# Filler matmuls on the tensor engine around the start of the token phase

A Trainium2 kernel in raw Bass, reviewed for correctness before it was run.

## The reference

~~~python
import numpy as np
import jax
import jax.numpy as jnp
def _softmax(x, axis=-1):
    return jax.nn.softmax(x, axis=axis)
def _gelu(x):
    return jax.nn.gelu(x, approximate=True)
def _silu(x):
    return jax.nn.silu(x)
def _sigmoid(x):
    return jax.nn.sigmoid(x)
def _layernorm(x, axis=-1, eps=1e-05):
    m = jnp.mean(x, axis=axis, keepdims=True)
    v = jnp.var(x, axis=axis, keepdims=True)
    return (x - m) / jnp.sqrt(v + eps)
def _scatter_add(tgt, idx, src, axis=0):
    return tgt.at[idx].add(src)
def _segment_sum(src, seg, n):
    return jax.ops.segment_sum(src, seg, n)
kernel_name = 'mk_metaformer_d1_conv_nchw128_r2_fd9990'
def setup_inputs(seed: int=0):
    np.random.seed(seed)
    _w = jnp.asarray
    def _rec_inputs():
        import jax
        import jax.numpy as jnp
        _gk = jax.random.key(seed)
        x = -0.0001142 + 0.9999 * jax.random.normal(jax.random.fold_in(_gk, 1), (16, 64, 36, 100), jnp.float32)
        return x
    x = _rec_inputs()
    def _L0_conv_setup():
        import jax, jax.numpy as jnp
        import numpy as np
        B, C, H, W = (16, 64, 36, 100)
        K, PAD = (9, 4)
        def conv1d(x, w):
            return jax.lax.conv_general_dilated(x, w, window_strides=(1,), padding=[(PAD, PAD)], dimension_numbers=('NCH', 'OIH', 'NCH'))
        def sweep_fwd(seq, w):
            def step(carry, row):
                new = row + jax.nn.relu(conv1d(carry, w))
                return (new, new)
            _, out = jax.lax.scan(step, seq[0], seq[1:])
            return jnp.concatenate([seq[:1], out], axis=0)
        def sweep_bwd(seq, w):
            rev = seq[::-1]
            def step(carry, row):
                new = row + jax.nn.relu(conv1d(carry, w))
                return (new, new)
            _, out = jax.lax.scan(step, rev[0], rev[1:-1])
            return jnp.concatenate([seq[:1], out[::-1], seq[-1:]], axis=0)
        key = jax.random.key(seed)
        kx, kd, ku, kr, kl = jax.random.split(key, 5)
        s = 0.03
        return {'x': jax.random.normal(kx, (B, C, H, W), jnp.float32), 'w_d': jax.random.normal(kd, (C, C, 1, K), jnp.float32) * s, 'w_u': jax.random.normal(ku, (C, C, 1, K), jnp.float32) * s, 'w_r': jax.random.normal(kr, (C, C, K, 1), jnp.float32) * s, 'w_l': jax.random.normal(kl, (C, C, K, 1), jnp.float32) * s}
    _L0_conv_all = _L0_conv_setup()
    _L0_conv_in = {k: v for k, v in _L0_conv_all.items() if k in ('w_d', 'w_u', 'w_r', 'w_l')}
    del _L0_conv_all
    def _L0_ffn_setup():
        import jax, jax.numpy as jnp
        import numpy as np
        B, N, D, C, E, K = (8, 4096, 64, 64, 8, 2)
        key = jax.random.key(seed)
        k0, k1, k2 = jax.random.split(key, 3)
        x = jax.random.normal(k0, (B, N, D), dtype=jnp.float32)
        router_w = jax.random.normal(k1, (D, E), dtype=jnp.float32) * 0.05
        router_b = jnp.zeros((E,), dtype=jnp.float32)
        expert_w = jax.random.normal(k2, (E, D, C), dtype=jnp.float32) * (1.0 / np.sqrt(D))
        expert_b = jnp.zeros((E, C), dtype=jnp.float32)
        return {'x': x, 'router_w': router_w, 'router_b': router_b, 'expert_w': expert_w, 'expert_b': expert_b}
    _L0_ffn_all = _L0_ffn_setup()
    _L0_ffn_in = {k: v for k, v in _L0_ffn_all.items() if k in ('router_w', 'router_b', 'expert_w', 'expert_b')}
    del _L0_ffn_all
    return {'x': x, 'L0_conv_w_d': _L0_conv_in['w_d'], 'L0_conv_w_u': _L0_conv_in['w_u'], 'L0_conv_w_r': _L0_conv_in['w_r'], 'L0_conv_w_l': _L0_conv_in['w_l'], 'L0_ffn_router_w': _L0_ffn_in['router_w'], 'L0_ffn_router_b': _L0_ffn_in['router_b'], 'L0_ffn_expert_w': _L0_ffn_in['expert_w'], 'L0_ffn_expert_b': _L0_ffn_in['expert_b']}
def reference(x, L0_conv_w_d, L0_conv_w_u, L0_conv_w_r, L0_conv_w_l, L0_ffn_router_w, L0_ffn_router_b, L0_ffn_expert_w, L0_ffn_expert_b):
    import jax
    import jax.numpy as jnp
    def _L0_conv_ref(x, w_d, w_u, w_r, w_l):
        import jax, jax.numpy as jnp
        import numpy as np
        B, C, H, W = (16, 64, 36, 100)
        K, PAD = (9, 4)
        def conv1d(x, w):
            return jax.lax.conv_general_dilated(x, w, window_strides=(1,), padding=[(PAD, PAD)], dimension_numbers=('NCH', 'OIH', 'NCH'))
        def sweep_fwd(seq, w):
            def step(carry, row):
                new = row + jax.nn.relu(conv1d(carry, w))
                return (new, new)
            _, out = jax.lax.scan(step, seq[0], seq[1:])
            return jnp.concatenate([seq[:1], out], axis=0)
        def sweep_bwd(seq, w):
            rev = seq[::-1]
            def step(carry, row):
                new = row + jax.nn.relu(conv1d(carry, w))
                return (new, new)
            _, out = jax.lax.scan(step, rev[0], rev[1:-1])
            return jnp.concatenate([seq[:1], out[::-1], seq[-1:]], axis=0)
        wd = w_d[:, :, 0, :]
        wu = w_u[:, :, 0, :]
        wr = w_r[:, :, :, 0]
        wl = w_l[:, :, :, 0]
        rows = jnp.transpose(x, (2, 0, 1, 3))
        rows = sweep_fwd(rows, wd)
        rows = sweep_bwd(rows, wu)
        x = jnp.transpose(rows, (1, 2, 0, 3))
        cols = jnp.transpose(x, (3, 0, 1, 2))
        cols = sweep_fwd(cols, wr)
        cols = sweep_bwd(cols, wl)
        return jnp.transpose(cols, (1, 2, 3, 0))
    def _L0_ffn_ref(x, router_w, router_b, expert_w, expert_b):
        import jax, jax.numpy as jnp
        import numpy as np
        B, N, D, C, E, K = (8, 4096, 64, 64, 8, 2)
        router_probs = jax.nn.softmax(x @ router_w + router_b, axis=-1)
        top_p, top_i = jax.lax.top_k(router_probs, K)
        top_p = top_p / jnp.sum(top_p, axis=-1, keepdims=True)
        expert_out = jnp.einsum('bnd,edc->bnec', x, expert_w) + expert_b
        gathered = jnp.take_along_axis(expert_out, top_i[..., None], axis=2)
        return jnp.einsum('bnk,bnkc->bnc', top_p, gathered)
    def _gn(v, G=32, eps=1e-05):
        B_, C_, H_, W_ = v.shape
        g = v.reshape(B_, G, C_ // G, H_, W_)
        m = jnp.mean(g, axis=(2, 3, 4), keepdims=True)
        s = jnp.var(g, axis=(2, 3, 4), keepdims=True)
        return ((g - m) / jnp.sqrt(s + eps)).reshape(v.shape)
    def _ln_c(v, eps=1e-06):
        m = jnp.mean(v, axis=1, keepdims=True)
        s = jnp.var(v, axis=1, keepdims=True)
        return (v - m) / jnp.sqrt(s + eps)
    def _ln_t(v, eps=1e-05):
        m = jnp.mean(v, axis=-1, keepdims=True)
        s = jnp.var(v, axis=-1, keepdims=True)
        return (v - m) / jnp.sqrt(s + eps)
    def _to_tokens(v):
        B_, C_, H_, W_ = v.shape
        return v.reshape(B_, C_, H_ * W_).transpose(0, 2, 1)
    def _from_tokens(t, like):
        B_, C_, H_, W_ = like.shape
        return t.transpose(0, 2, 1).reshape(B_, C_, H_, W_)
    x = x + _L0_conv_ref(_ln_c(x), L0_conv_w_d, L0_conv_w_u, L0_conv_w_r, L0_conv_w_l)
    t = _to_tokens(x)
    t = t + _L0_ffn_ref(_ln_t(t), L0_ffn_router_w, L0_ffn_router_b, L0_ffn_expert_w, L0_ffn_expert_b)
    x = _from_tokens(t, x)
    return x
_drawn_inputs = setup_inputs
def setup_inputs(seed=0):
    import zlib
    import numpy as np
    out = dict(_drawn_inputs(seed))
    spreads = {'L0_ffn_router_b': (0.0, 0.1), 'L0_ffn_expert_b': (0.0, 0.368)}
    factors = {}
    for name, (base, spread) in spreads.items():
        noise = np.random.default_rng([zlib.crc32(name.encode()), seed]).standard_normal(out[name].shape)
        drawn = base * np.exp(spread * noise) if base else spread * noise
        out[name] = jnp.asarray(drawn.astype(out[name].dtype))
    for name, factor in factors.items():
        out[name] = (out[name] * factor).astype(out[name].dtype)
    return out
~~~

## The kernel before

This version passed the check below.

Parts that the change does not touch are left out, as marked.

~~~python
from contextlib import ExitStack
import concourse.bass as bass
from concourse import mybir
F32 = mybir.dt.float32
F32R = mybir.dt.float32r
ALU = mybir.AluOpType
ACT = mybir.ActivationFunctionType
AX = mybir.AxisListType
def metaformer_kernel(nc, x, w_d, w_u, w_r, w_l, router_w, router_b, expert_w, expert_b, out):
    B, C, H, W = x.shape
    TAPS = w_d.shape[-1]
    E = expert_w.shape[0]
    P = 2 * C
    HP, WP = H // 2, W // 2
    SH = TAPS // 2 + 1
    SHIFTS = [0, -1, 1, -2, 2]
    TAPE = TAPS + 1
    G = 2
    BG = B // G
    REG = B * W
    NV, NH = BG * WP, HP * BG
    CH = 4
    BC = B // CH
    NC = REG // CH
    TN = 128
    TILES = -(-REG // TN)
    TAIL = REG - (TILES - 1) * TN
    NG = TILES * 2
    BIG = 1.0e30
    ctx = ExitStack()
    with ctx:
        def sb(name, shape, dt=F32):
            return ctx.enter_context(nc.sbuf_tensor(name, shape, dt))
        def sem(name):
            return ctx.enter_context(nc.semaphore(name))
# ... lines 36 to 42 left out
        NPAD = BG * (WP + 2)
        carry = parts[:, 4 * nwv:4 * nwv + 2 * G * NPAD].rearrange("p (l g b w) -> p l g b w", l=2, g=G, b=BG)
        tok = parts[:, :].rearrange("p (s l n) -> p s l n", s=2, l=2)
        NSM = NG * E
        scratch = sb("scratch", [P, 2 * E * P + 6 * NSM])
# ... lines 48 to 56 left out
        more = sb("more", [P, E * P])
        x_parts = sb("x_parts", [P, 2, 2, NC], F32R)
        sq_parts = parts[:, 2 * 2 * REG - 2 * 2 * NC:].rearrange("p (b l n) -> p b l n", b=2, l=2)
        gated = [scratch[:, 0:E * P], scratch[:, E * P:2 * E * P], late[:, 0:E * P], more[:, :]]
        gated = [g.rearrange("p (e m) -> p e m", e=E) for g in gated]
        early = act_buf[:, (HP - 8) * REG:(HP - 8) * REG + 3 * 4 * NC].rearrange("p (k b n) -> p k b n", k=3, b=4)
        kbuf = sb("kbuf", [P, G, HP, BG])
        sq = sb("sq", [P, 2, NC])
        lnv = sb("lnv", [P, 2, NC])
        rstd = sb("rstd", [P, 2, NC])
        ident = sb("ident", [P, P])
        mean_w = sb("mean_w", [P, P])
        center_w = sb("center_w", [P, P])
        mean_r = sb("mean_r", [P, P], F32R)
        center_r = sb("center_r", [P, P], F32R)
        eps_c = sb("eps_c", [P, 3])
# ... lines 73 to 78 left out
        twin = [ctx.enter_context(nc.psum_tensor(f"twin{i}", [P, 2, 512], F32)) for i in range(4)]
        banks = [twin[i // 2][:, i % 2] for i in range(8)]
        CONV = [0, 1]
        CEN, VAR = [2, 3], [4, 5]
        TLN = [4, 5]
        LOG, SUM = 6, 7
        PREP = [6, 7]
        FILL_D, FILL_V = [0, 1, 2, 3], [4, 5, 7, 4]
        ACT_TILES = (2, 4, 5, 6, 7, 8, 9, 10)
        TERMS = [(0, 0), (0, 1), (1, 0)]
        LAG = 2
        SEQ = 2 * TILES
        QUAD = 4
        GROUPS = -(-TILES // QUAD)
# ... lines 93 to 104 left out
        SMN = 17
        GAP_STEP = 8
        EX_STEP = 12
        STEP_AT = [(7, 0), (7, 1), (7, 2), (8, 0), (8, 1), (8, 2), (9, 0), (9, 1), (9, 2), (10, 0), (10, 1), (10, 2),
                   (11, 0), (11, 1), (11, 2), (12, 0), (12, 1)]
        LOGITS_AT = (4, 5, 5, 6)
        EXP_TILE = STEP_AT[GAP_STEP - 1][0] + 1
# ... lines 112 to 210 left out
        def _(pool):
# ... lines 212 to 216 left out
            def split_x(slot, c, n, b):
                m = n - 2 * CH
                src = x_in[:, slot, c * BC:(c + 1) * BC].rearrange("p b w -> p (b w)")
                pool.wait_ge(s_d, n - 1)
                nc.gpsimd.tensor_tensor(x_parts[:, b, 0], src, zero.to_broadcast([P, NC]), ALU.add).then_inc(s_xp, 1)
                pool.wait_ge(s_xp, 2 * m + 1)
                nc.gpsimd.tensor_tensor(x_parts[:, b, 1], src, x_parts[:, b, 0].bitcast(F32), ALU.subtract).then_inc(s_xp, 1)
# ... lines 224 to 237 left out
            def region(j, slot, ahead, visit):
                for p in range(TILES):
                    if ahead is not None and p in (6, 8, 10, 12):
                        if p == 6:
                            pool.wait_ge(s_x[slot], 32 * (HP // 2 + visit))
                        residual(ahead, slot, p // 2 - 3)
                    if j is not None:
                        pair_sums(j, slot, p)
            for g in range(G):
# ... lines 247 to 256 left out
        NCST = 4 + E + 3 + 1
        @block.scalar
        def _(act):
# ... lines 260 to 262 left out
            def square(n, b):
                act.wait_ge(s_d, n + 1)
                for dst in (sq_parts[:, b, 0], sq[:, b]):
                    act.activation(dst, banks[CEN[b]][:, 0:NC], ACT.Square).then_inc(s_sqa, 1)
            def inv_std(n, b):
                act.wait_ge(s_v, n + 1)
                act.wait_ge(s_xn, n + 1)
                act.activation(lnv[:, b], banks[VAR[b]][:, 0:NC], ACT.Ln, bias=eps_c[:, 0:1]).then_inc(s_ln, 1)
                act.wait_ge(s_ln, n + 1)
                act.activation(rstd[:, b], lnv[:, b], ACT.Exp, scale=-0.5).then_inc(s_r, 1)
            act.wait_ge(s_cst, NCST)
            for k in range(2 * CH + 2):
                if k < 2 * CH:
                    act.wait_ge(s_d, k + 1)
                    act.activation(early[:, 0, k % 4], banks[k % 4][:, 0:NC], ACT.Square).then_inc(s_sq, 1)
                if k >= 2:
                    act.wait_ge(s_v, k - 1)
                    if k >= 6:
                        act.wait_ge(s_xn, k - 3)
                    act.activation(early[:, 1, (k - 2) % 4], banks[4 + (k - 2) % 4][:, 0:NC], ACT.Ln,
                                   bias=eps_c[:, 0:1]).then_inc(s_ln, 1)
                    act.wait_ge(s_ln, k - 1)
# ... lines 285 to 308 left out
            with act.Fori(0, (HP - 2) // 2) as i:
                for u in range(2):
                    down_pair(2 * i + u, True)
            down_pair(HP - 2, False)
            for g in range(G):
# ... lines 314 to 347 left out
            def norm_square(j, c, bank=None):
                act.wait_ge(s_d2, CH * j + c + 1)
                src = banks[TLN[c % 2] if bank is None else bank]
                act.activation(sq[:, c % 2], src[:, 0:NC], ACT.Square).then_inc(s_sq2, 1)
            def norm_std(j, c, bank=None):
                n = CH * j + c
                src = banks[TLN[1 - c % 2] if bank is None else bank]
                act.wait_ge(s_v2, n + 1)
                act.activation(lnv[:, c % 2], src[:, 0:NC], ACT.Ln, bias=eps_c[:, 1:2]).then_inc(s_ln2, 1)
                act.wait_ge(s_ln2, n + 1)
                act.activation(rstd[:, c % 2], lnv[:, c % 2], ACT.Exp, scale=-0.5).then_inc(s_r2, 1)
            def first_part(j, slot, c, bank=None):
                xn = banks[TLN[c % 2] if bank is None else bank]
                act.wait_ge(s_xn2, CH * j + c + 1)
                if c == 0 and later(j - 1):
                    act.wait_ge(s_p, TILES * (j - 1))
                act.activation(tok[:, slot, 0, c * NC:(c + 1) * NC], xn[:, 0:NC], ACT.Identity, bias=1.0).then_inc(s_th, 1)
            def exponential(j):
                act.wait_ge(s_sm, SMN * j + GAP_STEP)
# ... lines 367 to 377 left out
            def region(j, slot, now, ahead):
                for p in range(TILES):
                    if now is not None and p == EXP_TILE:
                        exponential(now)
                    if now is not None and j is not None:
                        if p in (0, 2, 4):
                            first_part(now, 1 - slot, p // 2 + 1)
                        if p in (0, 2):
                            norm_square(now, p // 2 + 2)
                        if p in (1, 3):
                            norm_std(now, (p + 3) // 2)
                    if ahead is not None:
                        if p == 9:
                            norm_square(ahead, 0)
# ... lines 392 to 396 left out
                        if p == 12:
                            norm_std(ahead, 1)
                    if j is not None and p in ACT_TILES:
                        gate_odd(j, slot, p)
            norm_square(0, 0, FILL_D[0])
# ... lines 402 to 417 left out
        def _(dve):
# ... lines 419 to 448 left out
            dve.wait_ge(s_cst, NCST)
            nc.vector.tensor_copy(mean_r[:, :], mean_w[:, :]).then_inc(s_cr, 1)
            nc.vector.tensor_copy(center_r[:, :], center_w[:, :]).then_inc(s_cr, 1)
            def normalise_rows(n, b, j, c, centred=None, inv=None):
                if centred is None:
                    centred, inv = banks[CEN[b]][:, 0:NC], rstd[:, b]
                dve.wait_ge(s_r, n + 1)
                for q in range(2):
# ... lines 457 to 463 left out
            for k in range(2 * CH):
                normalise_rows(k, k % 4, k // CH, k % CH, banks[k % 4][:, 0:NC], early[:, 2, k % 4])
            dve.wait_ge(s_wraw_h, 4 * 16)
            space_taps(2)
# ... lines 468 to 505 left out
            def down_pair(i, before, norm):
                for m in range(CH):
                    def between():
                        if norm:
                            n = CH * i + m + 1
                            dve.wait_ge(s_sqa, 2 * n)
                            nc.vector.tensor_tensor(sq_parts[:, m % 2, 1], sq[:, m % 2],
                                                    sq_parts[:, m % 2, 0].bitcast(F32), ALU.subtract).then_inc(s_sqb, 1)
                        if m == 0 and before:
                            normalise_rows(CH * (i + 1) + CH - 1, 1, i + 1, CH - 1)
                        if m > 0 and norm:
                            normalise_rows(CH * (i + 2) + m - 1, (m - 1) % 2, i + 2, m - 1)
                    down_step(2 * i + 1 + m // G, m % G, between)
            down_pair(0, False, True)
            down_pair(1, True, True)
            with dve.Fori(1, (HP - 2) // 2) as i:
                for u in range(2):
                    down_pair(2 * i + u, True, True)
            down_pair(HP - 2, True, False)
            for g in range(G):
                down_step(H - 1, g, lambda: None)
# ... lines 527 to 543 left out
            PM = 2 * G
# ... lines 545 to 587 left out
            def normalise(j, c, bank=None):
                n = CH * j + c
                xn = banks[TLN[c % 2] if bank is None else bank][:, 0:NC]
                dve.wait_ge(s_r2, n + 1)
                nc.vector.tensor_tensor(xn, xn, rstd[:, c % 2], ALU.mult).then_inc(s_xn2, 1)
            def second_part(j, slot, c, bank=None):
                xn = banks[TLN[c % 2] if bank is None else bank]
                dve.wait_ge(s_th, CH * j + c + 1)
                span = slice(c * NC, (c + 1) * NC)
                nc.vector.scalar_tensor_tensor(tok[:, slot, 1, span], xn[:, 0:NC], 1.0, tok[:, slot, 0, span].bitcast(F32),
                                               ALU.add, ALU.subtract).then_inc(s_tl, 1)
            def spread(v):
# ... lines 600 to 647 left out
                nc.vector.tensor_tensor(dst, src, scl, ALU.mult).then_inc(s_g, 1)
            def add_out(j, g):
                lo, hi = g * QUAD, min((g + 1) * QUAD, TILES)
                width, off = (QUAD * TN, 0) if hi < TILES else (TAIL, TN - TAIL)
                dst = flat(j)[:, lo * TN:lo * TN + width]
                dve.wait_ge(s_y, TILES * j + hi)
                nc.vector.tensor_tensor(dst, banks[SUM][:, off:off + width], dst, ALU.add).then_inc(s_o, 1)
            def add_behind(j, p):
                for g in range(GROUPS):
                    end = min((g + 1) * QUAD, TILES) - 1 + LAG
                    if end == p:
                        add_out(j, g)
                    elif end == TILES + p and later(j):
                        add_out(j - 1, g)
            def region(j, slot, now, ahead):
                for p in range(TILES):
                    if now is not None and j is not None and p in (0, 2, 4):
                        normalise(now, p // 2 + 1)
                    if ahead is not None and p == 11:
                        normalise(ahead, 0)
                    for part in range(3):
                        if j is not None:
                            if part == 2:
                                add_behind(j, p)
                            elif part == 0:
                                gate_tile(j, slot, p)
                        if now is not None:
                            softmax(now, 1 - slot, (p, part))
                    if now is not None and j is not None and p in (0, 2, 4):
                        second_part(now, 1 - slot, p // 2 + 1)
                    if ahead is not None and p == 11:
                        second_part(ahead, slot, 0)
            for c in range(CH):
                normalise(0, c, FILL_D[c])
                second_part(0, 0, c, FILL_D[c])
            region(None, 1, 0, 1)
            region(0, 0, 1, 2)
            with dve.Fori(1, HP // 2 - 1) as i:
                region(2 * i - 1, 1, 2 * i, 2 * i + 1)
                region(2 * i, 0, 2 * i + 1, 2 * i + 2)
            region(HP - 3, 1, HP - 2, HP - 1)
            region(HP - 2, 0, HP - 1, None)
            region(HP - 1, 1, None, None)
            for g in range(GROUPS):
                if min((g + 1) * QUAD, TILES) - 1 + LAG >= TILES:
                    add_out(HP - 1, g)
        @block.tensor
        def _(pe):
            mm = nc.tensor.matmul
            def center(n, b):
                pe.wait_ge(s_xn, n + 1)
                pe.wait_ge(s_xp, 2 * (n - 2 * CH + 1))
                for l in range(2):
                    last = mm(banks[CEN[b]][:, 0:NC], center_r[:, :], x_parts[:, b, l], start=l == 0, stop=l == 1)
                last.then_inc(s_d, 1)
            def variance(n, b):
                pe.wait_ge(s_sqb, n - 2 * CH + 1)
                for l in range(2):
                    last = mm(banks[VAR[b]][:, 0:NC], mean_r[:, :], sq_parts[:, b, l], start=l == 0, stop=l == 1)
                last.then_inc(s_v, 1)
            pe.wait_ge(s_id, 1)
            pe.wait_ge(s_cst, NCST)
            for k in range(2 * CH + 1):
                if k < 2 * CH:
                    if k % CH == 0:
                        pe.wait_ge(s_x[k // CH], 32)
                    if k >= 4:
                        pe.wait_ge(s_xn, k - 1)
                    c = k % CH
                    mm(banks[k % 4][:, 0:NC], center_w[:, :],
                       x_in[:, k // CH, c * BC:(c + 1) * BC].rearrange("p b w -> p (b w)"),
                       start=True, stop=True).then_inc(s_d, 1)
                if k >= 1:
                    pe.wait_ge(s_sq, k)
                    mm(banks[4 + (k - 1) % 4][:, 0:NC], mean_w[:, :], early[:, 0, (k - 1) % 4],
                       start=True, stop=True).then_inc(s_v, 1)
            pe.wait_ge(s_xn, 2 + 2 * CH)
            for n in range(8):
                k = n // 2
                shifts = list(enumerate(SHIFTS))[0:4] if n % 2 == 0 else list(enumerate(SHIFTS))[4:SH]
                pe.wait_ge(s_tape, 2 * k + 2)
                for si, s in shifts:
                    t = 2 * s + TAPS // 2
                    taps = tape[:, k, t:t + 2].rearrange("p a c -> p (a c)")
                    last = nc.tensor.transpose(banks[n][:, (si % 4) * P:(si % 4 + 1) * P], taps, ident[:, :])
                last.then_inc(s_wt, 1)
            pe.wait_ge(s_eraw, 6 * 16)
            pe.wait_ge(s_wh, 8)
            pe.wait_ge(s_wv, 4)
            mm(banks[PREP[0]][:, 0:E * C], mean_w[:, :], ew[:, 0:E * C], start=True, stop=True)
            mm(banks[PREP[1]][:, 0:E], mean_w[:, :], ew[:, E * C:], start=True, stop=True).then_inc(s_cmean, 1)
            def row_step(t, k, g, middle=lambda: None):
                acc = banks[CONV[g]][:, 0:NV].rearrange("p (b w) -> p b w", b=BG)
                def taps(wpart, cpart, first, final):
                    for si, s in enumerate(SHIFTS):
                        lo, hi = (max(0, -s), min(WP, WP - s)) if abs(s) != 1 else (0, WP)
                        last = mm(acc[:, :, lo:hi], vw[:, k, wpart, si], carry[:, cpart, g, :, lo + s + 1:hi + s + 1],
                                  start=first and si == 0, stop=final and si == SH - 1)
                    return last
                pe.wait_ge(s_h[g], t)
                taps(0, 0, True, False)
                taps(1, 0, False, False)
                middle()
                pe.wait_ge(s_l[g], t)
                taps(0, 1, False, True).then_inc(s_mm[g], 1)
            def down_pair(i, before, norm):
                for m in range(CH):
                    n = CH * (i + 2) + m
                    def middle():
                        if m > 0 and norm or m == 0 and before:
                            variance(n - 1, (m - 1) % 2)
                    row_step(2 * i + 1 + m // G, 0, m % G, middle)
                    if norm:
                        center(n, m % 2)
            pe.wait_ge(s_cr, 2)
            down_pair(0, False, True)
            down_pair(1, True, True)
            with pe.Fori(2, HP - 2) as i:
                down_pair(i, True, True)
            down_pair(HP - 2, True, False)
            for g in range(G):
                row_step(H - 1, 0, g)
            with pe.Fori(H, 2 * H - 2) as t:
                for g in range(G):
                    row_step(t, 1, g)
            def col_step(u, k):
                for g in range(G):
                    pe.wait_ge(s_k[g], u)
                    for si, s in enumerate(SHIFTS):
                        lo, hi = max(0, -s), min(HP, HP - s)
                        last = mm(banks[CONV[g]][:, lo * BG:hi * BG], hw[:, k, si],
                                  kbuf[:, g, lo + s:hi + s].rearrange("p j b -> p (j b)"),
                                  start=si == 0, stop=si == SH - 1)
                    last.then_inc(s_hm[g], 1)
            with pe.Fori(1, W) as u:
                col_step(u, 0)
            with pe.Fori(W, 2 * W - 2) as u:
                col_step(u, 1)
            def center_tokens(j, c, bank=None):
                n = CH * j + c
                pe.wait_ge(s_t, n + 1)
                if bank is None:
                    pe.wait_ge(s_ln2, n)
                dst = banks[TLN[c % 2] if bank is None else bank]
                mm(dst[:, 0:NC], center_w[:, :], cols[:, j, c * BC:(c + 1) * BC].rearrange("p b w -> p (b w)"),
                   start=True, stop=True).then_inc(s_d2, 1)
            def variance_tokens(j, c, bank=None):
                n = CH * j + c
                pe.wait_ge(s_sq2, n + 1)
                if bank is None:
                    pe.wait_ge(s_tl, n)
                dst = banks[TLN[1 - c % 2] if bank is None else bank]
                mm(dst[:, 0:NC], mean_w[:, :], sq[:, c % 2], start=True, stop=True).then_inc(s_v2, 1)
            def tile_lo(p):
                return min(p * TN, REG - TN)
            def logits(j, slot, c):
                pe.wait_ge(s_tl, CH * j + c + 1)
                if c == 0 and later(j):
                    pe.wait_ge(s_sm, SMN * j)
                for p in range(TILES):
                    if c * NC < tile_lo(p) + TN <= (c + 1) * NC:
                        for l in range(2):
                            last = mm(banks[LOG][:, 4 * E * p:4 * E * (p + 1)], tok[:, slot, l, tile_lo(p):tile_lo(p) + TN],
                                      rm[:, :, :, :].rearrange("p l q e -> p (l q e)"), start=l == 0, stop=l == 1)
                if c == CH - 1:
                    last.then_inc(s_lt, 1)
            def experts(j, slot, p):
                n, span = TILES * j + p, slice(tile_lo(p), tile_lo(p) + TN)
                if later(n - 1):
                    pe.wait_ge(s_g, n - 1)
                if p >= 2:
                    if p - 2 in ACT_TILES:
                        pe.wait_ge(s_ga, act_gates(j, p - 2))
                elif later(j) and TILES + p - 2 in ACT_TILES:
                    pe.wait_ge(s_ga, act_gates(j - 1, TILES + p - 2))
                for k, (l, b) in enumerate(TERMS):
                    for q in range(2):
                        half = slice(q * C, (q + 1) * C)
                        last = mm(twin[(TILES * slot + p) % 2][:, q, 0:E * C], tok[half, slot, l, span], em[half, b],
                                  start=k == 0, stop=k == len(TERMS) - 1)
                last.then_inc(s_p, 1)
            def sum_experts(j, slot, p):
                n = TILES * j + p
                pe.wait_ge(s_ps, n + 1)
                if p % QUAD == 0:
                    pe.wait_ge(s_o, GROUPS * j + p // QUAD + 2)
                at = (p % QUAD) * TN
                for e in range(E // 2):
                    last = mm(banks[SUM][:, at:at + TN], stage(slot, p)[:, e], ident[:, :],
                              start=e == 0, stop=e == E // 2 - 1, is_transpose=True)
                last.then_inc(s_y, 1)
            def region(j, slot, now, ahead):
                for p in range(TILES):
                    if j is not None:
                        experts(j, slot, p)
                    if now is not None:
                        if j is not None and p in (1, 3):
                            variance_tokens(now, (p + 3) // 2)
                        if j is not None and p in (0, 2):
                            center_tokens(now, p // 2 + 2)
                        for c in range(CH):
                            if p == LOGITS_AT[c]:
                                logits(now, 1 - slot, c)
                    if ahead is not None:
                        if p == 9:
                            center_tokens(ahead, 0)
                        if p in (10, 12):
                            variance_tokens(ahead, p // 2 - 5)
                        if p == 11:
                            center_tokens(ahead, 1)
                    if j is not None:
                        if p >= LAG:
                            sum_experts(j, slot, p - LAG)
                        elif later(j):
                            sum_experts(j - 1, 1 - slot, TILES + p - LAG)
            pe.wait_ge(s_em, 10)
            center_tokens(0, 0, FILL_D[0])
            for c in range(CH):
                if c < CH - 1:
                    center_tokens(0, c + 1, FILL_D[c + 1])
                if c == CH - 1:
                    pe.wait_ge(s_ln2, 1)
                variance_tokens(0, c, FILL_V[c])
            region(None, 1, 0, 1)
            region(0, 0, 1, 2)
            with pe.Fori(1, HP // 2 - 1) as i:
                region(2 * i - 1, 1, 2 * i, 2 * i + 1)
                region(2 * i, 0, 2 * i + 1, 2 * i + 2)
            region(HP - 3, 1, HP - 2, HP - 1)
            region(HP - 2, 0, HP - 1, None)
            region(HP - 1, 1, None, None)
            for p in range(TILES - LAG, TILES):
                sum_experts(HP - 1, 1, p)
_INS = ['x', 'L0_conv_w_d', 'L0_conv_w_u', 'L0_conv_w_r', 'L0_conv_w_l',
        'L0_ffn_router_w', 'L0_ffn_router_b', 'L0_ffn_expert_w', 'L0_ffn_expert_b']
def kernel(**inputs):
    import numpy as np
    import concourse.bacc as bacc
    from concourse.bass_utils import run_bass_kernel_spmd
    nc = bacc.Bacc("TRN2", target_bir_lowering=False, num_devices=1)
    arrays, args = {}, []
    for name in _INS:
        a = np.ascontiguousarray(inputs[name])
        arrays[name] = a
        args.append(nc.dram_tensor(name, a.shape, mybir.dt.from_np(a.dtype), kind="ExternalInput").ap())
    shape = arrays['x'].shape
    args.append(nc.dram_tensor("result", shape, F32, kind="ExternalOutput").ap())
    metaformer_kernel(nc, *args)
    r = run_bass_kernel_spmd(nc, [arrays], core_ids=[0])
    return r.results[0]["result"]
~~~

## The change

The tensor engine has little to do while the token-norm pipeline fills and while the first region has no expert matmuls, so its clock can drop back to half rate. `idle_turns(n)` issues throwaway float32r matmuls, `mean_r` against an already allocated slice of `tok`, into the `SUM` bank, which no expert sum uses yet. Six go before the first `center_tokens`, four in each of the four fill steps, and four at each tile position from 3 on in `region(None, 1, 0, 1)`. Their results are never read, so later real matmuls should find the array warm at no cost in semaphores.

~~~diff
--- before.py
+++ after.py
@@ -844,8 +844,10 @@
                         if j is not None and p in (1, 3):
                             variance_tokens(now, (p + 3) // 2)
                         if j is not None and p in (0, 2):
                             center_tokens(now, p // 2 + 2)
+                        if j is None and p >= 3:
+                            idle_turns(4)
                         for c in range(CH):
                             if p == LOGITS_AT[c]:
                                 logits(now, 1 - slot, c)
                     if ahead is not None:
@@ -859,11 +861,16 @@
                         if p >= LAG:
                             sum_experts(j, slot, p - LAG)
                         elif later(j):
                             sum_experts(j - 1, 1 - slot, TILES + p - LAG)
+            def idle_turns(n):
+                for _ in range(n):
+                    mm(banks[SUM][:, 0:NC], mean_r[:, :], tok[:, 1, 0, 0:NC], start=True, stop=True)
             pe.wait_ge(s_em, 10)
+            idle_turns(6)
             center_tokens(0, 0, FILL_D[0])
             for c in range(CH):
+                idle_turns(4)
                 if c < CH - 1:
                     center_tokens(0, c + 1, FILL_D[c + 1])
                 if c == CH - 1:
                     pe.wait_ge(s_ln2, 1)
~~~

## The check

The check is the build for the chip, then a run in the instruction-level simulator with its race detector on. The run must end, and the outputs must be finite and agree with the reference within bounds. The ways it can end:

A. it passes
B. a data race: two accesses to the same memory (SBUF, PSUM or DRAM) that nothing orders, a PSUM bank conflict among them
C. a semaphore race: a wait that different increments can meet, or an increment or clear that is not ordered with a wait and can change what the wait sees
D. deadlock or hang: instructions wait on each other for ever, whether the build finds the cycle, the simulator stops, or the run times out
E. NaN or inf turns up in an output or on the way
F. wrong values: finite, but they differ from the reference by more than the check allows
G. a read of memory that was never written or still holds another tile's data, or an access out of bounds
H. the build refuses the kernel: no space, an operand or instruction that the hardware rules do not allow, or a check of the builder such as low-precision accumulation
I. the chip stops the program with an error

## The review, before the run

Sizes: REG = 16·100 = 1600, NC = 400, TILES = 13, CH = 4. The change adds 6 + 16 + 10·4 = 62 matmuls. None of them waits on or increments a semaphore, so safety rests on three operands: `banks[SUM]` (bank 7), `mean_r`, and `tok[:, 1, 0, 0:NC]`.

**Bank 7 during the fill: least trusted.** `SUM` is 7, but `FILL_V = [4, 5, 7, 4]` also gives bank 7 to the fill. `variance_tokens(0, 2, FILL_V[2])` writes the variance of chunk 2 into `banks[7][:, 0:400]` and raises `s_v2` to 3.

The scalar engine's `norm_std(0, 2, ...)` waits `s_v2 >= 3`, then runs Ln on that bank. Its call is in the omitted lines, but the variance exists nowhere else.

The tensor engine's order around it is:
- c = 2: `idle_turns(4)`, `center_tokens(0, 3, ...)`, `variance_tokens(0, 2, bank 7)`.
- c = 3: `idle_turns(4)` into bank 7 with `start=True`, then `pe.wait_ge(s_ln2, 1)`, then `variance_tokens(0, 3, bank 4)`.

No wait stands between the variance matmul and the four overwrites. Ln for chunk 2 cannot begin before that variance completes, so the overwrites follow at once while Ln is starting or waiting. Even the later `s_ln2 >= 1` covers only chunk 0; protecting bank 7 would need `s_ln2 >= 3` before the filler.

The turns at p = 3, 4 and 5 of the first region are not ordered with that Ln either. `logits` for chunk 2 waits `s_tl >= 3` at p = 5, after that position's turns. Only from p = 6 is the Ln provably finished.

This is an unordered write against a read of the same columns. The Trainium skill's page "PSUM — Partial Sum Buffer" also counts TensorE writing while ScalarE reads one bank and quadrant as a collision. If the run went on, Ln would see averages of old carry data, possibly negative, hence wrong values or NaN.

In the earlier version the next writer of bank 7 was `sum_experts` in `region(0, 0, 1, 2)`. All four `logits` calls had by then waited up to `s_tl >= 4`, so the reuse was ordered.

**`tok[:, 1, 0, 0:NC]`: a second open place.** In `region(None, 1, 0, 1)`, `ahead` is 1 and `slot` is 1, so the scalar engine's `first_part(1, 1, 0)` writes exactly these columns. It waits `s_xn2 >= 5`, which follows `variance_tokens(1, 0)` at p = 10.

The filler at p = 12 still reads the slice. `center_tokens(1, 1)` at p = 11 waits `s_ln2 >= 5`, the Ln, and not `s_th >= 5`. The first wait that covers the write is in `variance_tokens(1, 1)`, after the p = 12 filler. That read and write are unordered too.

**Initialised read: looks safe.** The slice is columns 3200..3599 of `parts`. With vertical weights in 2·2·5·128 = 2560 columns, `carry` covers 2560..4223, so the slice holds old carry values. `tok` slot 0 ends at 3199 and `sq_parts` starts at 4800.

**`mean_r`: safe.** It has its own allocation, and the tensor engine passed `pe.wait_ge(s_cr, 2)` long before.

**Earlier bank 7 users: likely safe.** The weight transposes and `PREP[1]` precede `s_wh`, `s_wv` and `s_em` waits; the readers are partly in omitted lines.

**Build: safe.** Both operands are F32R, as in `center`. The output is 128 × 400 fp32 within one 512-column bank. `idle_turns` is defined before `region` is called.

**Deadlock and counts: safe.** No semaphore changes. Each filler has `start=True, stop=True`, and `sum_experts` later rewrites its own columns.

Chances: A 2%, B 91%, C 1%, D 0.5%, E 2.5%, F 2%, G 0.5%, H 0.3%, I 0.2%.

Forecast: B.

## The result

The version failed with a data race.

~~~text
PsumBankConflict: PSUM bank conflict (core 0): Activation READ(twin3) and the earlier PE WRITE(twin3) both use PSUM bank 7, partitions 0-31, and nothing orders them: the earlier instruction is PE instruction #4363 and engine Activation is only synchronized with PE instructions through #4359. Two engines may not access one 2048-byte PSUM bank within the same 32-partition quadrant at the same time, reads included and whether or not their bytes overlap (here partitions 0-127 on PE and 0-127 on Activation): the bank is one single-ported RAM per partition and the hardware does not arbitrate. On trn2 the NEFF runs to completion and NRT reports TRAINIUM_NC_ERROR_TYPE_PSUM_COLLISION (NRT_EXEC_COMPLETED_WITH_ERR, code 1004), a colliding read can return corrupted data and a colliding Activation or DVE write is mostly dropped; measured for every pairing of a PE write, an Activation read or write and a DVE read or write in one block, clean across quadrants and across banks. Order the two with a semaphore wait, or put them on different banks. (neuron-cc's scheduler fences such pairs, in a pass concourse does not run; Tile serializes the accesses to each PSUM bank.)
Prior Instruction I-4375 :  PE Matmult out=[dt.float32@twin3_set+512:[[1024, 128], [1, 400]]] in=[dt.float32r@parts_set+3200:[[6400, 128], [1, 400]], dt.float32r@mean_r_set:[[128, 128], [1, 128]]] start_tensor_calc=True stop_tensor_calc=True tile_size=(128, 128) tile_position=(0, 0) 
Current Instruction I-1202 : ACT Activation wait:S[s_v2]>=3 out=[dt.float32@lnv_set:[[800, 128], [1, 400]]] in=[dt.float32@twin3_set+512:[[1024, 128], [1, 400]], dt.float32@eps_c_set+1:[[3, 128], [1, 1]], 1, 0] func=ActivationFunctionType.Ln  update:S[s_ln2]++1
~~~

## The repair

A later version passed the same check. Against the failing version:

~~~diff
--- before.py
+++ after.py
@@ -839,43 +839,44 @@
             def region(j, slot, now, ahead):
                 for p in range(TILES):
                     if j is not None:
                         experts(j, slot, p)
                     if now is not None:
                         if j is not None and p in (1, 3):
                             variance_tokens(now, (p + 3) // 2)
                         if j is not None and p in (0, 2):
                             center_tokens(now, p // 2 + 2)
-                        if j is None and p >= 3:
-                            idle_turns(4)
+                        if j is None and p >= 4:
+                            pe.wait_ge(s_ln2, 3)
+                            idle_turns(4, SUM)
                         for c in range(CH):
                             if p == LOGITS_AT[c]:
                                 logits(now, 1 - slot, c)
                     if ahead is not None:
                         if p == 9:
                             center_tokens(ahead, 0)
                         if p in (10, 12):
                             variance_tokens(ahead, p // 2 - 5)
                         if p == 11:
                             center_tokens(ahead, 1)
                     if j is not None:
                         if p >= LAG:
                             sum_experts(j, slot, p - LAG)
                         elif later(j):
                             sum_experts(j - 1, 1 - slot, TILES + p - LAG)
-            def idle_turns(n):
-                for _ in range(n):
-                    mm(banks[SUM][:, 0:NC], mean_r[:, :], tok[:, 1, 0, 0:NC], start=True, stop=True)
+            def idle_turns(n, bank):
+                for _ in range(2 * n):
+                    mm(banks[bank][:, 0:P], mean_r[:, :], center_r[:, :], start=True, stop=True)
             pe.wait_ge(s_em, 10)
-            idle_turns(6)
+            idle_turns(6, LOG)
             center_tokens(0, 0, FILL_D[0])
             for c in range(CH):
-                idle_turns(4)
+                idle_turns(4, LOG)
                 if c < CH - 1:
                     center_tokens(0, c + 1, FILL_D[c + 1])
                 if c == CH - 1:
                     pe.wait_ge(s_ln2, 1)
                 variance_tokens(0, c, FILL_V[c])
             region(None, 1, 0, 1)
             region(0, 0, 1, 2)
             with pe.Fori(1, HP // 2 - 1) as i:
                 region(2 * i - 1, 1, 2 * i, 2 * i + 1)
~~~

## Why

**The fault.** `idle_turns` writes `banks[SUM]`, and `SUM` is 7. During the fill that bank is in use, because `FILL_V = [4, 5, 7, 4]` sends chunk 2's variance there. The scalar engine must still read it.

The PE order near the end of the fill is:
1. At c = 2, `variance_tokens(0, c, FILL_V[c])` writes columns 0..399 of bank 7 and raises `s_v2` to 3.
2. At c = 3, `idle_turns(4)` writes the same columns four times with `start=True`. `center_tokens` is skipped at c = 3, and no wait stands between steps 1 and 2.
3. Only then comes `pe.wait_ge(s_ln2, 1)`, which covers chunk 0's Ln alone.

The tool's two instructions match this. The read is `Activation wait:S[s_v2]>=3 ... func=ActivationFunctionType.Ln` on `twin3_set+512`, which is bank 7. Since `norm_std` waits `n + 1`, n is 2 and the read is chunk 2's. The write has `in=[dt.float32r@parts_set+3200:...` and `mean_r_set`, which is the filler.

The scalar engine is synchronized with PE through #4359, and the write is #4363. If #4359 is the variance matmul whose semaphore the Ln waits on, and each filler is one instruction, the four fillers are #4360 to #4363. The message therefore fits the last filler at c = 3.

This is more than a shared bank. The fillers can replace the variance before, or while, Ln reads it. Before the change, the next writer of bank 7 was `sum_experts` in `region(0, 0, 1, 2)`, after `logits` had waited up to `s_tl >= 4`.

**What the repair does.** `idle_turns(6, LOG)` and `idle_turns(4, LOG)` move the fill's fillers to bank 6. Neither `FILL_D` nor `FILL_V` names that bank, and the first `logits` write to it comes at p = 4 of the first region. These lines remove the reported pair.

In the region, `logits` uses bank 6, so the fillers stay on `SUM`. `pe.wait_ge(s_ln2, 3)` now holds them until chunk 2's Ln has finished. Both changes order or separate the accesses, so they cure the fault rather than hide it.

**Other lines of the repair.** Replacing `tok[:, 1, 0, 0:NC]` by `center_r[:, :]` plays no part in the reported conflict. It does remove a second hazard visible in the code. In the first region `ahead` is 1 and `slot` is 1. `second_part(ahead, slot, 0)` on the vector engine shows that `first_part` must fill this slice, and it waits `s_xn2 >= 5`. That follows `variance_tokens(1, 0)` at p = 10.

The fillers at p = 11 and p = 12 come after that matmul. No PE wait is seen to cover the write before those inside `variance_tokens(1, 1)` at p = 12, where `s_tl >= 5` does. No message shows this race; the one printed is the bank conflict. `center_r` is a constant, ordered by `pe.wait_ge(s_cr, 2)`.

The step from `p >= 3` to `p >= 4` drops one group of fillers and orders nothing. Doubling the count and using 128 columns change how much filler work is issued, not its order.

**Not settled.** The parts of the repair were not run separately. Whether the region's first fillers would have raced with chunk 2's Ln without the new wait depends on the scalar engine's order, in omitted lines. `variance_tokens(0, 3)` waits `s_sq2 >= 4`, which would cover that Ln if `norm_square(0, 3)` came after it.

## On a chip

It can do harm on a chip. By the code, nothing keeps the fillers from replacing chunk 2's variance before Ln reads it, so that chunk's normalisation can be wrong. The Trainium skill's page "PSUM — Partial Sum Buffer" adds that a TensorE write and a ScalarE read of one bank and quadrant at once raise `PSUM_COLLISION`, end with status 1004 and can corrupt the read; no chip run is shown.

## The review in hindsight

The review was right, and it named the exact pair the tool reported. The deciding step was not to take `SUM` for idle because no expert sum used it yet. It translated `SUM` to 7 and found 7 again in `FILL_V`. It then listed the PE order at c = 2 and c = 3 and found "No wait stands between the variance matmul and the four overwrites."

Two details are loose. It says of the region's turns at p = 3, 4 and 5 that they "are not ordered with that Ln either". It did not weigh the `pe.wait_ge(s_sq2, n + 1)` in `variance_tokens(0, 3)`, which could order them, depending on the scalar engine's order in omitted lines.

On the `tok` slice it names only the filler at p = 12. The one at p = 11 also follows `variance_tokens(1, 0)` with no wait covering `first_part`. Neither point affects the forecast.

## What to carry to other kernels

When throwaway work is added to keep an engine busy, its output is still a write and its input still a read. Reduce every bank name to its number and look for that number under all other names, including lists used only in a prologue. Then list the engine's instructions from the last real write of that bank to the filler, and require a wait that covers every reader of that write. Ask the same of other engines' accesses to the bank before and after the filler, and of the writers of the filler's input. A result that nobody reads makes the filler's own value harmless, not what it overwrites.
